# A change to a kernel

A Trainium2 kernel in raw Bass. Each change is traced through the code before it is run; then its result is given, and at the end why.

## The inputs

From the reference program:

~~~python
kernel_name = 'mk_adj_ffn_d2_adj_256_98c791'
~~~

The reference program's inputs, by name, type and shape:

~~~text
x: float32 [64, 256, 256]
adj: float32 [64, 256, 256]
nodemask: float32 [64, 256]
L0_gnn_W: float32 [256, 256]
L0_gnn_b: float32 [256]
L0_ffn_sW1: float32 [256, 256]
L0_ffn_sb1: float32 [256]
L0_ffn_sW2: float32 [256, 128]
L0_ffn_sb2: float32 [128]
L0_ffn_sW3: float32 [128, 256]
L0_ffn_sb3: float32 [256]
L0_ffn_eW1: float32 [4, 256, 128]
L0_ffn_eb1: float32 [4, 128]
L0_ffn_eW2: float32 [4, 128, 64]
L0_ffn_eb2: float32 [4, 64]
L0_ffn_eW3: float32 [4, 64, 256]
L0_ffn_eb3: float32 [4, 256]
L0_ffn_gW: float32 [256, 4]
L0_ffn_gb: float32 [4]
L1_gnn_W: float32 [256, 256]
L1_gnn_b: float32 [256]
L1_ffn_router_w: float32 [8, 256]
L1_ffn_w1: float32 [8, 256, 256]
L1_ffn_b1: float32 [8, 256]
L1_ffn_w2: float32 [8, 256, 256]
L1_ffn_b2: float32 [8, 256]
~~~

## The kernel

This version passes the check below. Parts that the changes do not touch are left out, as marked.

~~~python
from contextlib import ExitStack
import numpy as np
import concourse.bass as bass
from concourse import mybir
fp32 = mybir.dt.float32
f32r = mybir.dt.float32r
bf16 = mybir.dt.bfloat16
i32 = mybir.dt.int32
ALU = mybir.AluOpType
ACT = mybir.ActivationFunctionType
AX = mybir.AxisListType
P = 128
GRAPHS, N, D = 64, 256, 256
TOK = GRAPHS * N
T = 4
PT = T * P
PAIRS = GRAPHS // 2
RING = 4
KD = D // P
E0, E1 = 4, 8
# ... lines 21 to 23 left out
ROW = D + 5
# ... lines 25 to 62 left out
BANK, USE, HI_USE, USES, HI_USES = {}, {}, {}, [0] * 8, [0] * 8
for _j, _b in JOBS:
    USES[_b] += 1
    BANK[_j], USE[_j] = _b, USES[_b]
# ... lines 67 to 81 left out
def build(nc, a, out):
# ... lines 83 to 85 left out
    with ctx:
        def sem(name):
            return ctx.enter_context(nc.semaphore(name))
        def keep(name, shape, dt=fp32, stack=ctx):
            return stack.enter_context(nc.sbuf_tensor(name, shape, dt))
# ... lines 91 to 101 left out
        rW = keep("rW", [P, KD, E1])
# ... lines 103 to 105 left out
        minus_half = keep("minus_half", [P, 16])
        warm = keep("warm", [P, 1])
        minus_ones = keep("minus_ones", [P, P])
        mask_rows = keep("mask_rows", [P, P])
        mask_cols = keep("mask_cols", [P, P])
# ... lines 111 to 117 stand in the diff
        bstage = keep("bstage", [P, B0_COLS], fp32, stage_stack)
        btmp = keep("btmp", [P, P], f32r, stage_stack)
        ostage = keep("ostage", [16, D], fp32, stage_stack)
# ... lines 121 to 127 left out
        A = ExitStack()
        def ka(name, shape, dt=fp32):
            return keep(name, shape, dt, A)
        xnY = ka("xnY", [P, T, D])
        xThY, xTlY = ka("xThY", [P, KD, PT], f32r), ka("xTlY", [P, KD, PT], f32r)
        ThY, TlY = ka("ThY", [P, T, D], f32r), ka("TlY", [P, T, D], f32r)
        xnB = ka("xnB", [P, T, D])
        xThB, xTlB = ka("xThB", [P, KD, PT], f32r), ka("xTlB", [P, KD, PT], f32r)
        xT3 = ka("xT3", [P, KD, PT])
        st = {q: ka("st" + q, [P, T, 6]) for q in "0123"}
        mv = {q: ka("mv" + q, [P, T, 2]) for q in "0123"}
        vp = {q: ka("vp" + q, [P, 16]) for q in "0123"}
        rs = {q: ka("rs" + q, [P, 16]) for q in "0123"}
        deg, dz, nz = ka("deg", [P, T]), ka("dz", [P, T]), ka("nz", [P, T])
        dsc = [ka(f"dsc_{s}", [P, 3, T]) for s in range(RING)]
        ch = {n: ka("ch_" + n, [P, 2 * T, E1]) for n in ("lg", "key", "ex", "pr", "r1", "oh1", "r2", "oh2", "msk", "w", "c")}
# ... lines 144 to 146 left out
        idx_f = ka("idx_f", [P, 2, T])
# ... lines 148 to 163 left out
        hh, hl = ka("hh", [P, 4, PT], f32r), ka("hl", [P, 4, PT], f32r)
# ... lines 165 to 175 left out
        b2r = kc("b2r", [P, E1 * D], f32r)
        U, UT, V2 = 8, 2, 2
# ... lines 178 to 194 left out
        ps = [ctx.enter_context(nc.psum_tensor(f"bank{b}", [P, 512], fp32)) for b in range(8)]
        bank_full = [sem(f"bank_full{b}") for b in range(8)]
        hi_done = [sem(f"hi_done{b}") for b in range(8)]
        bank_free = [sem(f"bank_free{b}") for b in range(8)]
        w_loaded, w_hi, w_ready = sem("w_loaded"), sem("w_hi"), sem("w_ready")
        mb_kept = sem("mb_kept")
        bias_loaded, rows_in = sem("bias_loaded"), sem("bias_rows_in")
        fold_in = [sem(f"fold_in{i}") for i in range(3)]
        fold_sum, folded = sem("fold_sum"), sem("folded")
        misc = sem("setup_steps")
        x_loaded, adj_loaded = [sem(f"x_loaded{s}") for s in range(RING)], [sem(f"adj_loaded{s}") for s in range(2)]
        deg_ready = sem("deg_ready")
        var_ready = {q: sem("var_ready" + q) for q in "0123"}
        rstd_ready = {q: sem("rstd_ready" + q) for q in "0123"}
# ... lines 209 to 214 stand in the diff
        mask_ready, idx_ready = sem("mask_ready"), sem("idx_ready")
        choice_steps, dz_ready = sem("choice_steps"), sem("dz_ready")
        pow_ready = {q: sem("pow_ready" + q) for q in "0123"}
        st_ready, mv_ready = {q: sem("st_ready" + q) for q in "0123"}, {q: sem("mv_ready" + q) for q in "0123"}
        scattered = [sem(f"scattered{s}") for s in range(2)]
        last_scattered = [sem(f"last_scattered{r}") for r in range(2)]
        counts_ready, padded, table_ready = sem("counts_ready"), sem("padded"), sem("table_ready")
        m_loaded, mw_hi, mw_ready = sem("m_loaded"), sem("mw_hi"), sem("mw_ready")
        mw_loaded = [sem(f"mw_loaded{w}") for w in range(2)]
        b1_loaded, mw_sum, mw_folded = sem("b1_loaded"), sem("mw_sum"), sem("mw_folded")
        slot_used = sem("slot_used")
        g_loaded = [sem(f"g_loaded{u}") for u in range(U)]
        returned = [sem(f"returned{u}") for u in range(U)]
        rows_full, gT_hi, gT_lo = sem("rows_full"), sem("gT_hi"), sem("gT_lo")
        hid_full, hf_ready = sem("hid_full"), sem("hf_ready")
        hidT_full, hT_hi, hT_lo = sem("hidT_full"), sem("hT_hi"), sem("hT_lo")
        out_full, y_scaled, y_ready, sel_ready = sem("out_full"), sem("y_scaled"), sem("y_ready"), sem("sel_ready")
        dve_setup, act_steps, a_done, b_steps, mb_steps = (sem(n) for n in ("dve_setup", "act_steps", "a_done", "b_steps", "mb_steps"))
        b2_clear = sem("b2_clear")
        mask_turned, mask_loaded, held = sem("mask_turned"), sem("mask_loaded"), sem("held")
        block = ctx.enter_context(nc.Block())
        def val(n, per, k):
            turn, a_turn, first = n
            return first * per + k if a_turn == 0 else turn * (a_turn * per) + (first * per + k)
        def ago(n, d):
            return n[0], n[1], n[2] - d
        def slot(n, ring=RING):
            return n[2] % ring
        def rows_of(n, per, count):
            return bass.ds(val(n, per, 0), count)
        def w0(half, name, lo, cols):
            c0, _ = W0[name]
# ... lines 247 to 258 left out
        def fold_views(i):
            for name, o in fold_places(i):
# ... lines 261 to 263 left out
                else:
                    yield by_k(name), o.unsqueeze(1).to_broadcast([P, KD, BIAS_OF[name][1]])
        def b3(ap, n):
            return ap.unsqueeze(2).to_broadcast([P, T, n])
        def hold(eng):
# ... lines 269 to 276 stand in the diff
                step((None, 0, k))
            with eng.Fori(0, TURNS) as j:
                for u in range(RING):
# ... lines 280 to 283 left out
            return 16 * (n[2] // 2) + 16 if n[1] == 0 else n[0] * (16 * n[1] // 2) + 16 * (n[2] // 2) + 16
        def x_value(n):
            return 16 * (n[2] // RING) + 16 if n[1] == 0 else n[0] * 16 + 16 * (n[2] // RING) + 16
        def scatter_value(n):
            each = 2 * T * 16
            return each * (n[2] // 2) + each if n[1] == 0 else n[0] * (each * n[1] // 2) + each * (n[2] // 2) + each
        def active(n):
            return n[1] != 0 or 0 <= n[2] < PAIRS
        def starts(n):
            return n[2] + 1 < PAIRS if n[1] == 0 else True
        MIXED, LAST = HALF_UNIT // LONG, UNITS // LONG
# ... lines 295 to 318 left out
        def _(sp):
# ... lines 320 to 350 left out
            def keep_biases():
                sp.wait_ge(mb_steps, 1)
                for i, part in enumerate((mb_hi, mb_lo)):
                    sp.dma_start(bias_parts[i], part[:, :].bitcast(fp32)).then_inc(mb_kept, 16)
            def load_experts():
                last = (None, 0, PAIRS - 1)
                sp.wait_ge(bank_free[BANK["O1g1"]], val(last, USES[BANK["O1g1"]], USE["O1g1"] + 1))
                sp.dma_start(b1_row[0:1, :], a["b1"].rearrange("(a e) n -> a (e n)", a=1)).then_inc(b1_loaded, 16)
                for w, name in enumerate(("w1", "w2")):
                    halves = mstage[:, w * HALF_W:(w + 1) * HALF_W].rearrange("p (e k n) -> p e k n", e=E1, k=KD)
                    for e in range(E1):
# ... lines 362 to 368 stand in the diff
                        sp.wait_ge(bank_full[BANK["ATg1"]], val(ago(k, 1), USES[BANK["ATg1"]], USE["ATg1"]))
                        hold(sp)
                        sp.wait_ge(deg_ready, val(ago(k, 1), 1, 1))
                        hold(sp)
                    load_adj(nxt)
                if starts(k):
                    if active(d):
                        sp.wait_ge(xn_ready["3"], val(d, 1, 1))
# ... lines 377 to 383 left out
            sp.wait_ge(counts_ready, 1)
            def fill_up(r):
                for row in loaded(mybir.EngineType.SP, cnt_i, r * E1, E1, E1 * CAP):
                    sp.dma_start(routed[r][bass.ds(row, P), :], fillers).then_inc(padded, 16)
            fill_up(0)
            sp.wait_ge(scattered[0], (PAIRS // 2 + 1) * 2 * T * 16)
            sp.wait_ge(scattered[1], PAIRS // 2 * 2 * T * 16)
            sp.wait_ge(last_scattered[0], T * 16)
            sp.sem_inc(a_done, 1)
            sp.wait_ge(mb_kept, 2 * 16)
            sp.wait_ge(b2_clear, 1)
            for i, row in enumerate((0, 1)):
                sp.dma_start(b2r[row:row + 1, :].bitcast(fp32), bias_parts[i].rearrange("(a e) n -> a (e n)", a=1)).then_inc(m_loaded, 16)
# ... lines 397 to 402 left out
            def second_rank():
                fill_up(1)
                sp.wait_ge(padded, 2 * R * 16)
                sp.wait_ge(last_scattered[1], T * 16)
# ... lines 407 to 412 left out
        def _(act):
# ... lines 414 to 417 left out
            def high(job, n, dst, func=ACT.Copy):
                full(job, n)
                nc.scalar.activation(dst, ps[BANK[job]][:, :], func).then_inc(hi_done[BANK[job]], 1)
            def high_lifted(job, n, dst):
                full(job, n)
                nc.scalar.activation(dst, ps[BANK[job]][:, :], ACT.Copy, bias=LIFT).then_inc(hi_done[BANK[job]], 1)
# ... lines 424 to 441 left out
            def norm(n, q, src, dst):
                act.wait_ge(rstd_ready[q], val(n, 1, 1))
                for t in range(T):
                    ins = nc.scalar.activation(dst[:, t, 0:D], src[:, t, :], ACT.Identity, scale=rs[q][:, t:t + 1], bias=rs[q][:, 12 + t:13 + t])
                ins.then_inc(xn_ready[q], 1)
# ... lines 447 to 451 left out
            def split_high(i):
                lo, hi = W0_SPLIT[i:i + 2]
                if i < 3:
                    act.wait_ge(folded, i + 1)
                else:
                    act.wait_ge(w_loaded, 8 * 16)
                nc.scalar.activation(w0h[:, lo:hi], stage[:, lo:hi], ACT.Copy).then_inc(w_hi, 1)
# ... lines 459 to 464 left out
            def router_in(n, i):
                job = f"xT3k{i}"
                full(job, n)
                nc.scalar.activation(xT3[:, i, :], ps[BANK[job]][:, :], ACT.Copy).then_inc(bank_free[BANK[job]], 1)
            def weights_high(h):
# ... lines 470 to 472 left out
                else:
                    act.wait_ge(mw_folded, 2 * (h - 1))
# ... lines 475 to 482 stand in the diff
                    norm(a, "0", x[0], xnA)
                    split_high(0)
                    lead_rows(a)
                    lead_adj(a)
                if A:
                    act.wait_ge(scale_ready, val(a, 1, 1))
                    high_scaled("T0g0", a, ThA, 0, dsc[slot(a)][:, 0, :])
# ... lines 490 to 535 stand in the diff
                if B:
# ... lines 537 to 543 stand in the diff
                    conv_out("M1", c, 0, dsc[slot(c)][:, 2, :])
                if starts(k):
                    norm(nxt, "0", x[slot(nxt)], xnA)
                if B:
                    expert_out(1, b)
                    for i in range(2):
                        act.wait_ge(gated, val(b, 2, i + 1))
# ... lines 551 to 566 stand in the diff
            act.wait_ge(w_ready, 2)
            row_of = lambda src: (src if len(src.shape) == 1 else src.rearrange("e n -> (e n)")).rearrange("(a n) -> a n", a=1)
            for name, src in (("g0", a["g0b"]), ("g1", a["g1b"]), ("sb1", a["sb1"]), ("gb", a["gb"]), ("eb1", a["eb1"])):
# ... lines 570 to 622 left out
        def _(dve):
            V = nc.vector
            def low(job, n, dst, hi, op=None):
                dve.wait_ge(hi_done[BANK[job]], val(n, HI_USES[BANK[job]], HI_USE[job]))
                bank = ps[BANK[job]]
                if op is None:
                    ins = V.tensor_tensor(dst, bank[:, :], hi, ALU.subtract)
                else:
                    ins = V.scalar_tensor_tensor(out=dst, in0=bank[:, :], scalar=0.0, in1=hi, op0=op, op1=ALU.subtract)
                ins.then_inc(bank_free[BANK[job]], 1)
            def low_lifted(job, n, dst, hi):
                dve.wait_ge(hi_done[BANK[job]], val(n, HI_USES[BANK[job]], HI_USE[job]))
                V.scalar_tensor_tensor(out=dst, in0=ps[BANK[job]][:, :], scalar=LIFT, in1=hi, op0=ALU.add, op1=ALU.subtract)\
                    .then_inc(bank_free[BANK[job]], 1)
# ... lines 637 to 653 left out
            def summed(n, name):
                for q in range(2):
                    job = f"{name}g{q}"
                    dve.wait_ge(bank_free[BANK[job]], val(n, USES[BANK[job]], USE[job] + 1))
            def stats(n, q, src):
# ... lines 659 to 668 left out
                V.tensor_scalar(vp[q][:, 0:T], mv[q][:, :, 1], LN_EPS, None, ALU.add).then_inc(var_ready[q], 1)
            def degree_factors(n):
                dve.wait_ge(deg_ready, val(n, 1, 1))
                V.tensor_scalar(dz[:, :], deg[:, :], 0.0, None, ALU.is_equal).then_inc(dz_ready, 1)
                dve.wait_ge(dz_ready, val(n, 1, 1))
                V.tensor_tensor(vp["0"][:, 4:8], deg[:, :], dz[:, :], ALU.add)
                V.tensor_scalar(nz[:, :], dz[:, :], -1.0, 1.0, ALU.mult, ALU.add)
                V.tensor_scalar(vp["0"][:, 8:12], deg[:, :], 1.0, DEG_EPS, ALU.add, ALU.add).then_inc(var_ready["0"], 1)
            def scales(n):
                dve.wait_ge(rstd_ready["0"], val(n, 1, 1))
                s = slot(n)
# ... lines 680 to 686 stand in the diff
                    k[0] += 1
                    ins.then_inc(choice_steps, 1)
                def settle():
                    dve.wait_ge(choice_steps, val(b, CHOICE_STEPS, k[0]))
# ... lines 691 to 693 left out
                if B:
                    job = "GL"
                    dve.wait_ge(bank_full[BANK[job]], val(b, USES[BANK[job]], USE[job]))
                    gates = ps[BANK[job]][:, 0:T * 2 * E0].rearrange("p (t e) -> p t e", t=T)
                    after(V.tensor_copy(ch["lg"][:, 0:T, 0:E0], gates[:, :, 0:E0]))
                    settle()
                    V.tensor_tensor(ch["lg"][:, 0:T, 0:E0], ch["lg"][:, 0:T, 0:E0], gates[:, :, E0:2 * E0], ALU.add).then_inc(bank_free[BANK[job]], 1)
# ... lines 701 to 715 left out
                V.tensor_scalar(ch["key"][:, :, :], ch["r1"][:, :, :], KEY_FLOOR, None, ALU.max).then_inc(shift_ready, 1)
# ... lines 717 to 748 left out
                after(V.tensor_tensor(ch["pr"][:, :, :], ch["ex"][:, :, :], b8(cs["rs"][:, :]), ALU.mult))
# ... lines 750 to 766 left out
                if B:
# ... lines 768 to 771 left out
                    V.tensor_tensor(cb[:, :, 8:12], ch["c"][:, 0:T, 0:E0], cb[:, :, 0:4].bitcast(fp32), ALU.subtract).then_inc(cb_ready, 1)
                else:
                    V.sem_inc(choice_steps, 2)
# ... lines 775 to 790 stand in the diff
                    after(V.tensor_tensor(rt["pos"][:, :, :], ps[BANK[job]][:, 0:T * R].rearrange("p (t e) -> p t e", t=T),
                                          base[:, :].unsqueeze(1).to_broadcast([P, T, R]), ALU.add))
                    settle()
                    after(V.tensor_tensor(rt["q1"][:, :, :], rt["pos"][:, :, 0:E1], ch["oh1"][:, T:2 * T, :], ALU.mult))
# ... lines 795 to 810 stand in the diff
                for ins in [V.scalar_tensor_tensor(out=w, in0=sums, scalar=1.0 / (LIFT * D), in1=w, op0=ALU.mult, op1=ALU.add)
                            for w, sums in fold_views(i)]:
                    pass
                ins.then_inc(folded, 1)
            def split_low(i):
                lo, hi = W0_SPLIT[i:i + 2]
                dve.wait_ge(w_hi, i + 1)
                V.tensor_tensor(w0l[:, lo:hi], stage[:, lo:hi], w0h[:, lo:hi].bitcast(fp32), ALU.subtract).then_inc(w_ready, 1)
# ... lines 819 to 854 left out
            def weights_low(h):
                dve.wait_ge(mw_hi, h + 1)
# ... lines 857 to 911 stand in the diff
                    other_biases()
                    for i in range(1, 4):
                        split_low(i)
                    gate_weights()
# ... lines 916 to 936 stand in the diff
                    for i in range(2):
# ... lines 938 to 940 left out
                        V.tensor_tensor(ps[BANK[job]][:, :], ps[BANK[job]][:, :], ef[:, i, :], ALU.mult).then_inc(gated, 1)
                    for i in range(2):
                        job = f"G{i}"
                        dve.wait_ge(gh_ready, val(b, 2, i + 1))
# ... lines 945 to 950 stand in the diff
                    gated_sum(b, 0)
                if starts(k):
                    scales(nxt)
                    lead_adj(nxt)
                if B:
# ... lines 956 to 964 stand in the diff
            V.memset(ostage[:, :], 0.0).then_inc(w_ready, 1)
            V.memset(minus_half[:, :], -0.5)
            V.memset(ch["lg"][:, :, :], KEY_FLOOR)
# ... lines 968 to 1048 left out
            def finish(t, u, r):
# ... lines 1050 to 1061 left out
                else:
                    dve.wait_ge(sel_ready, n + 1)
                    V.sem_inc(y_ready, 1)
                V.sem_inc(slot_used, 1)
# ... lines 1066 to 1074 left out
            hidden_low(0, 0, 0)
            over_units(dve, unit)
        @block.gpsimd
        def _(pool):
            G = nc.gpsimd
            for s in range(2):
                pool.dma_start(idx_credit[:, 2 * s:2 * s + 2], a["consts"][:, 0:2]).then_inc(scattered[s], 2 * T * 16)
            for u in range(U):
                pool.dma_start(idx_credit[:, 4 + 2 * u:6 + 2 * u], a["consts"][:, 0:2]).then_inc(returned[u], UT * 16)
            pool.wait_ge(dve_setup, 3)
            def power(n, q, cols):
                per = 2 if q == "0" else 1
                pool.wait_ge(var_ready[q], val(n, per, per))
                G.tensor_tensor(rs[q][:, 0:cols], vp[q][:, 0:cols], minus_half[:, 0:cols], ALU.pow).then_inc(pow_ready[q], 1)
                pool.wait_ge(pow_ready[q], val(n, 1, 1))
                G.tensor_tensor(rs[q][:, 12:16], vp[q][:, 12:16], rs[q][:, 0:T], ALU.mult).then_inc(rstd_ready[q], 1)
# ... lines 1091 to 1122 stand in the diff
                pool.wait_ge(y_ready, unit_of(t, u) + (V2 + 1))
                hold(pool)
                q = u % U
                for i in range(UT):
                    at = bass.IndirectOffsetOnAxis(ap=isel[q][:, i, 0:1], axis=0)
# ... lines 1128 to 1130 left out
                    else:
                        G.indirect_dma_start(out=out, out_offset=at, in_=ysb[q][:, i, :], in_offset=None,
                                             bounds_check=TOK - 1, oob_is_err=False, compute_op=ALU.add).then_inc(returned[q], 16)
            def all_returned():
                for u in range(U):
                    turns = HALF_UNIT // U + (1 if u < HALF_UNIT % U else 0)
                    pool.wait_ge(returned[u], (turns + 1) * UT * 16)
            over_units(pool, send_back, all_returned)
        @block.tensor
        def _(pe):
            mm, turn = nc.tensor.matmul, nc.tensor.transpose
            ident = cst[:, C_ID:C_ID + P]
            def free(job, n):
                pe.wait_ge(bank_free[BANK[job]], val(n, USES[BANK[job]], USE[job]))
            def read_out(job, n):
                pe.wait_ge(bank_free[BANK[job]], val(n, USES[BANK[job]], USE[job] + 1))
            def filled(job, ins):
                ins.then_inc(bank_full[BANK[job]], 1)
# ... lines 1149 to 1152 left out
            def W(name, lo, cols):
                return w0(0, name, lo, cols), w0(1, name, lo, cols)
            def transposes(n, name, src, blocks=range(KD)):
                for k in blocks:
                    job = f"{name}k{k}"
                    free(job, n)
                    for t in range(T):
                        ins = turn(ps[BANK[job]][:, t * P:(t + 1) * P], src[:, t, k * P:(k + 1) * P], ident)
                    filled(job, ins)
            def linear(n, name, xt, h, l, w, graphs=range(2)):
# ... lines 1163 to 1188 left out
            def dense(n, job, weights, rights, bias):
                free(job, n)
                o = ps[BANK[job]][:, :]
                if bias is not None:
                    mm(o, brow[:, bias:bias + P], ones_r[:, :], start=True, stop=False)
                for k, (w, x_) in enumerate(zip(weights, rights)):
                    ins = mm3(o, w, x_, bias is None and k == 0, k == len(weights) - 1)
                filled(job, ins)
            def experts_in(n, i):
                e_blocks = [W("eW1", i * D + k * EH1, EH1) for k in range(KD)]
                dense(n, f"E1e{i}", e_blocks, [(xThB[:, k, :], xTlB[:, k, :]) for k in range(KD)], None)
            def experts_mid(n, i):
                for e in range(2):
                    read_out(f"E1e{2 * i + e}", n)
                dense(n, f"EP{i}", [W("eW2", (2 * i + e) * P, P) for e in range(2)], [H[(2 * (i + 1) + e) % 4] for e in range(2)], None)
            H = [(hh[:, m, :], hl[:, m, :]) for m in range(4)]
# ... lines 1205 to 1224 left out
            def expert_sums(first, end):
                pe.wait_ge(b1_loaded, 16)
                pe.wait_ge(mw_loaded[0], 16 * E1)
                for h in range(first, end):
                    pe.wait_ge(bank_free[h], USES[h] * PAIRS + 1)
                    two = mstage[:, h * HALF_W // 4:(h + 1) * HALF_W // 4].rearrange("p (e k n) -> p e k n", e=2, k=KD)
                    mm(ps[h][:, :], ones_r[0:1, 0:P].bitcast(fp32), b1_row[0:1, h * 2 * D:(h + 1) * 2 * D], start=True, stop=False)
                    for k in range(KD):
# ... lines 1233 to 1240 stand in the diff
                    pe.wait_ge(w_ready, 3)
                if k[1] == 0 and k[2] == 1:
                    pe.wait_ge(w_ready, 7)
                if A:
                    linear(a, "T0", "xT0", xThA, xTlA, "g0", (0,))
# ... lines 1246 to 1261 stand in the diff
                    job = "GL"
                    free(job, b)
                    for t in range(T):
                        o = ps[BANK[job]][:, t * 2 * E0:(t + 1) * 2 * E0]
                        for i in range(KD):
                            cols = slice(t * P, (t + 1) * P)
# ... lines 1268 to 1305 stand in the diff
                    mm(bank[:, R:T * R], tri_b[:, :], mb[:, 1:T, :], start=False, stop=False)
# ... lines 1307 to 1312 stand in the diff
                    free(job, b)
                    for t in range(T):
# ... lines 1315 to 1318 left out
                if B:
                    experts_mid(b, 1)
                    read_out("CBT", b)
                    for i in range(2):
                        job = f"G{i}"
                        free(job, b)
# ... lines 1325 to 1331 stand in the diff
                    if not B:
                        lead_adj(nxt)
                if B:
# ... lines 1335 to 1447 left out
~~~

## The check

Each version is built for the chip and then run in the instruction-level simulator with its race detector on. The run must end, and the outputs must be finite and agree with the reference within bounds. A version can fail by a data race, a semaphore race, a deadlock, NaN or inf, wrong values, a read of memory that it has not written, or a refusal by the build. The simulator fills memory that was never written with NaN and refuses most reads of bytes that still belong to an earlier tile. The race detector takes semaphore waits and drains, with what follows from them, as order. Queue order serves between TensorE's matmuls and transposes, except in the row-tile case below; on another engine it does not order a compute instruction's write after an earlier compute instruction's read, whatever the distance. It also counts as data races, when nothing orders them, two engines on one PSUM bank and 32-partition quadrant, reads included; two matmuls from different row tiles of one tiling mode into one bank and quadrant; and two Pool instructions in which different Q7 cores both read or both write the same 16 partitions, the cores being counted from each operand's start partition. A wait on an engine's compute instruction covers its earlier compute instructions. Most reads of SBUF or PSUM bytes last written under another tensor's name are refused, padding included.

## Change 1, to the kernel above

~~~diff
--- before.py
+++ after.py
@@ -111,7 +111,7 @@
         idx_credit = keep("idx_credit", [P, 4 + 16])
         cnt_i = keep("cnt_i", [P, 3 * R], i32)
         cnt_f = keep("cnt_f", [P, 4 * R])
-        pay = [keep(f"pay_{s}", [P, T, ROW]) for s in range(2)]
+        pay = [keep(f"pay_{s}", [P, T, ROW]) for s in range(RING)]
         idx = [keep(f"idx_{s}", [P, 2, T], i32) for s in range(2)]
         stage_stack = ExitStack()
         stage = keep("stage", [P, W0_COLS], fp32, stage_stack)
@@ -209,6 +209,7 @@
         xn_ready = {q: sem("xn_ready" + q) for q in "0123"}
         nb_steps = sem("power_steps")
         scale_ready = sem("scale_ready")
+        row_scaled = sem("row_scaled")
         conv_scaled = {n: sem("conv_scaled" + n) for n in ("M0", "M1")}
         shift_ready, exp_ready, diff_ready, exp2_ready, cb_ready = (sem(s) for s in ("shift_ready", "exp_ready", "diff_ready", "exp2_ready", "cb_ready"))
         gated, gh_ready = sem("gated"), sem("gh_ready")
@@ -269,8 +270,8 @@
             eng.sem_inc(held, 1)
         def loaded(engine, table, first, count, most):
             return nc.values_load_multi_w_load_instructions(table[0:1, bass.ds(first, count)], engines=(engine,), min_val=0, max_val=most)[1]
-        STEPS = PAIRS + RING - 1
-        FIRST = RING
+        STEPS = PAIRS + RING
+        FIRST = RING + 1
         TURNS = (PAIRS - 1 - FIRST) // RING
         def over_steps(eng, step):
             for k in range(FIRST):
@@ -362,7 +363,7 @@
                         sp.dma_start(halves[:, e, :, :], kp(a[name][e])).then_inc(mw_loaded[w], 16)
             def step(k):
                 d, nxt = ago(k, 3), ago(k, -1)
-                if k[1] == 0 and k[2] == STEPS - 2:
+                if k[1] == 0 and k[2] == STEPS - 3:
                     load_experts()
                 if starts(k):
                     if k[1] != 0 or k[2] >= 1:
@@ -475,8 +476,8 @@
                     cols = slice((h - 2) * HALF_W // 2, (h - 1) * HALF_W // 2)
                 nc.scalar.activation(w1h[:, cols], mstage[:, cols], ACT.Copy).then_inc(mw_hi, 1)
             def step(k):
-                a, b, c, d, nxt = k, ago(k, 1), ago(k, 2), ago(k, 3), ago(k, -1)
-                A, B, C_, D_ = active(a), active(b), active(c), active(d)
+                a, b, c, d, e, nxt = k, ago(k, 1), ago(k, 2), ago(k, 3), ago(k, 4), ago(k, -1)
+                A, B, C_, D_, E_ = active(a), active(b), active(c), active(d), active(e)
                 last = k[1] == 0 and k[2] == STEPS - 1
                 if k[1] == 0 and k[2] == 0:
                     act.wait_ge(x_loaded[0], 16)
@@ -490,46 +491,43 @@
                 if B:
                     for i in range(KD):
                         high_lifted(f"xT1k{i}", b, xThB[:, i, :])
-                if D_:
-                    router_in(d, 0)
                 if A:
                     high_scaled("T0g1", a, ThA, 1, dsc[slot(a)][:, 0, :])
+                if C_:
+                    norm(c, "2", x[slot(c)], xnY)
                 if D_:
-                    router_in(d, 1)
+                    if d[1] != 0 or d[2] >= RING:
+                        act.wait_ge(scattered[slot(d, 2)], scatter_value(ago(d, 2)))
+                    norm(d, "3", x[slot(d)], pay[slot(d)])
+                if B or E_:
+                    act.wait_ge(shift_ready, val(b, 1, 1))
+                    nc.scalar.activation(ch["ex"][:, :, :], ch["key"][:, :, :], ACT.Exp).then_inc(exp_ready, 1)
+                if B:
+                    for m in range(2):
+                        high(f"S1m{m}", b, hh[:, m, :], ACT.Relu)
                 if starts(k):
                     degrees(nxt)
+                if B or E_:
+                    act.wait_ge(diff_ready, val(b, 1, 1))
+                    nc.scalar.activation(ch["pr"][:, 0:T, :], ch["w"][:, 0:T, :], ACT.Exp).then_inc(exp2_ready, 1)
                 if C_:
-                    norm(c, "2", x[slot(c)], xnY)
-                if B or D_:
-                    act.wait_ge(shift_ready, val(b, 1, 1))
-                    nc.scalar.activation(ch["ex"][:, :, :], ch["key"][:, :, :], ACT.Exp).then_inc(exp_ready, 1)
-                if B:
-                    for m in range(2):
-                        high(f"S1m{m}", b, hh[:, m, :], ACT.Relu)
+                    for i in range(KD):
+                        high_lifted(f"xT2k{i}", c, xThY[:, i, :])
                 if A:
                     for q in range(2):
                         conv_out("M0", a, q, dsc[slot(a)][:, 0, :])
-                    if k[1] == 0 and k[2] == 0:
-                        for i in range(1, 4):
-                            split_high(i)
-                if C_:
-                    for i in range(KD):
-                        high_lifted(f"xT2k{i}", c, xThY[:, i, :])
+                if k[1] == 0 and k[2] == 0:
+                    for i in range(1, 4):
+                        split_high(i)
                 if B:
                     for i in range(2):
                         high(f"E1e{i}", b, hh[:, 2 + i, :], ACT.Relu)
-                if B or D_:
-                    act.wait_ge(diff_ready, val(b, 1, 1))
-                    nc.scalar.activation(ch["pr"][:, 0:T, :], ch["w"][:, 0:T, :], ACT.Exp).then_inc(exp2_ready, 1)
+                if D_:
+                    router_in(d, 0)
                 if B:
                     high("S2", b, s2h[:, :], ACT.Relu)
-                if A:
-                    if k[1] == 0 and k[2] == 0:
-                        act.wait_ge(w_ready, 7)
-                        act.wait_ge(mb_kept, 2 * 16)
-                    norm(a, "1", x[slot(a)], xnB)
-                if last:
-                    nc.scalar.activation(warm[:, :], minus_half[:, 0:1], ACT.Gelu)
+                if D_:
+                    router_in(d, 1)
                 if C_:
                     for q in range(2):
                         high_scaled(f"T1g{q}", c, ThY, q, dsc[slot(c)][:, 1, :])
@@ -537,7 +535,6 @@
                     high("E1e2", b, hh[:, 0, :], ACT.Relu)
                     expert_out(0, b)
                     high("E1e3", b, hh[:, 1, :], ACT.Relu)
-                if B:
                     full("CBT", b)
                     nc.scalar.activation(cbT[0:16, :], ps[BANK["CBT"]][0:16, :], ACT.Copy).then_inc(bank_free[BANK["CBT"]], 1)
                 if C_:
@@ -551,16 +548,20 @@
                         nc.scalar.activation(gh[:, i, :], ps[BANK[f"G{i}"]][:, :], ACT.Copy).then_inc(gh_ready, 1)
                 if C_:
                     conv_out("M1", c, 1, dsc[slot(c)][:, 2, :])
-                if k[1] == 0 and k[2] == STEPS - 2:
+                if k[1] == 0 and k[2] == STEPS - 3:
                     weights_high(0)
                     weights_high(1)
+                if last:
+                    nc.scalar.activation(warm[:, :], minus_half[:, 0:1], ACT.Gelu)
                 if starts(k):
                     lead_rows(nxt)
+                if A:
+                    if k[1] == 0 and k[2] == 0:
+                        act.wait_ge(w_ready, 7)
+                        act.wait_ge(mb_kept, 2 * 16)
+                    norm(a, "1", x[slot(a)], xnB)
                 if starts(k):
                     lead_adj(nxt)
-                if C_:
-                    act.wait_ge(scattered[slot(c, 2)], scatter_value(c))
-                    norm(c, "3", x[slot(c)], pay[slot(c, 2)])
             rows = bass.ds(0, PT)
             act.dma_start(adj[0][:, :, :], a["adj"][rows, :].rearrange("(t p) f -> p t f", p=P)).then_inc(adj_loaded[0], 16)
             act.dma_start(x[0][:, :, :], a["x"][rows, :].rearrange("(t p) f -> p t f", p=P)).then_inc(x_loaded[0], 16)
@@ -680,7 +681,7 @@
                 V.tensor_tensor(dsc[s][:, 0, :], rs["0"][:, 4:8], nz[:, :], ALU.mult)
                 V.tensor_copy(dsc[s][:, 1, :], rs["0"][:, 8:12])
                 V.tensor_tensor(dsc[s][:, 2, :], rs["0"][:, 8:12], mask_cols[:, rows_of(n, T, T)], ALU.mult).then_inc(scale_ready, 1)
-            CHOICE_STEPS = 37
+            CHOICE_STEPS = 34
             def choices(b, d, B, D_):
                 k = [0]
                 def after(ins):
@@ -775,16 +776,13 @@
                     k[0] += 2
                 yield "gates"
                 if D_:
-                    s = slot(d, 2)
+                    s, at = slot(d), slot(d, 2)
                     after(V.tensor_tensor(rt["q1"][:, :, :], ch["c"][:, T:2 * T, :], ch["oh1"][:, T:2 * T, :], ALU.mult))
                     after(V.tensor_tensor(rt["q2"][:, :, :], ch["c"][:, T:2 * T, :], ch["oh2"][:, T:2 * T, :], ALU.mult))
                     settle()
                     after(V.reduce_sum(pay[s][:, :, D:D + 1], rt["q1"][:, :, :], axis=AX.X))
                     after(V.reduce_sum(pay[s][:, :, D + 1:D + 2], rt["q2"][:, :, :], axis=AX.X))
                     after(V.tensor_copy(pay[s][:, :, D + 2:D + 3], tok[:, :].unsqueeze(2)))
-                    dve.wait_ge(rstd_ready["3"], val(d, 1, 1))
-                    after(V.tensor_tensor(pay[s][:, :, D + 3:D + 4], vp["3"][:, 0:T].unsqueeze(2), rs["3"][:, 0:T].unsqueeze(2), ALU.mult))
-                    after(V.tensor_copy(pay[s][:, :, D + 4:D + 5], mv["3"][:, :, 0:1]))
                     settle()
                     job = "POS"
                     dve.wait_ge(bank_full[BANK[job]], val(d, USES[BANK[job]], USE[job]))
@@ -795,16 +793,15 @@
                     after(V.tensor_tensor(rt["q2"][:, :, :], rt["pos"][:, :, E1:R], ch["oh2"][:, T:2 * T, :], ALU.mult))
                     V.tensor_tensor(base[:, :], ps[BANK[job]][:, T * R:(T + 1) * R], base[:, :], ALU.add).then_inc(bank_free[BANK[job]], 1)
                     after(V.tensor_scalar(tok[:, :], tok[:, :], float(PT), None, ALU.add))
-                    after(V.tensor_scalar(pay[s][:, :, D + 3:D + 4], pay[s][:, :, D + 3:D + 4], 1.0, None, ALU.add))
                     yield
                     settle()
                     after(V.reduce_sum(idx_f[:, 0, :], rt["q1"][:, :, :], axis=AX.X))
                     after(V.reduce_sum(idx_f[:, 1, :], rt["q2"][:, :, :], axis=AX.X))
                     settle()
-                    V.tensor_copy(idx[s][:, :, :], idx_f[:, :, :]).then_inc(idx_ready, 1)
+                    V.tensor_copy(idx[at][:, :, :], idx_f[:, :, :]).then_inc(idx_ready, 1)
                 else:
-                    V.sem_inc(choice_steps, 14)
-                    k[0] += 14
+                    V.sem_inc(choice_steps, 11)
+                    k[0] += 11
                 assert k[0] == CHOICE_STEPS, k[0]
             def fold(i):
                 dve.wait_ge(fold_sum, i + 1)
@@ -857,55 +854,71 @@
                 lo = HALF_W + h * HALF_W // 2 if h < 2 else (h - 2) * HALF_W // 2
                 cols = slice(lo, lo + HALF_W // 2)
                 V.tensor_tensor(w1l[:, cols], mstage[:, cols], w1h[:, cols].bitcast(fp32), ALU.subtract).then_inc(mw_ready, 1)
+            def row_scales(n):
+                s = slot(n)
+                dve.wait_ge(rstd_ready["3"], val(n, 1, 1))
+                V.tensor_tensor(pay[s][:, :, D + 3:D + 4], vp["3"][:, 0:T].unsqueeze(2), rs["3"][:, 0:T].unsqueeze(2), ALU.mult).then_inc(row_scaled, 1)
+                V.tensor_copy(pay[s][:, :, D + 4:D + 5], mv["3"][:, :, 0:1])
+                dve.wait_ge(row_scaled, val(n, 2, 1))
+                V.tensor_scalar(pay[s][:, :, D + 3:D + 4], pay[s][:, :, D + 3:D + 4], 1.0, None, ALU.add).then_inc(row_scaled, 1)
             def step(k):
-                a, b, c, d, nxt = k, ago(k, 1), ago(k, 2), ago(k, 3), ago(k, -1)
-                A, B, C_, D_ = active(a), active(b), active(c), active(d)
-                if k[1] == 0 and k[2] == STEPS - 1:
-                    dve.wait_ge(rstd_ready["3"], PAIRS)
-                    V.memset(b2r[:, :].bitcast(fp32), 0.0).then_inc(b2_clear, 1)
-                    weights_low(0)
-                    weights_low(1)
-                chain = choices(b, d, B, D_) if B or D_ else iter(())
+                a, b, c, d, e, nxt = k, ago(k, 1), ago(k, 2), ago(k, 3), ago(k, 4), ago(k, -1)
+                A, B, C_, D_, E_ = active(a), active(b), active(c), active(d), active(e)
+                chain = choices(b, e, B, E_) if B or E_ else iter(())
                 go = lambda: next(chain, None)
                 if k[1] == 0 and k[2] == 0:
                     lead_rows(a)
                     lead_adj(a)
+                if C_:
+                    stats(c, "2", x[slot(c)])
+                if B:
+                    for i in range(KD):
+                        low_lifted(f"xT1k{i}", b, xTlB[:, i, :], xThB[:, i, :].bitcast(fp32))
+                if D_:
+                    summed(d, "M1")
+                    stats(d, "3", x[slot(d)])
                 if A:
                     low_scaled("T0g0", a, TlA, ThA, 0, dsc[slot(a)][:, 0, :])
-                if B:
-                    for i in range(KD):
-                        low_lifted(f"xT1k{i}", b, xTlB[:, i, :], xThB[:, i, :].bitcast(fp32))
-                if C_:
-                    stats(c, "2", x[slot(c)])
+                go()
+                go()
                 if A:
                     low_scaled("T0g1", a, TlA, ThA, 1, dsc[slot(a)][:, 0, :])
                 go()
                 go()
                 go()
-                if B:
-                    for m in range(2):
-                        low(f"S1m{m}", b, hl[:, m, :], hh[:, m, :].bitcast(fp32), ALU.max)
+                if D_:
+                    row_scales(d)
                 go()
+                go()
+                if B:
+                    low("S1m0", b, hl[:, 0, :], hh[:, 0, :].bitcast(fp32), ALU.max)
+                go()
+                if B:
+                    low("S1m1", b, hl[:, 1, :], hh[:, 1, :].bitcast(fp32), ALU.max)
                 for i in range(KD):
                     if C_:
                         low_lifted(f"xT2k{i}", c, xTlY[:, i, :], xThY[:, i, :].bitcast(fp32))
-                    go()
+                for mark in chain:
+                    if mark == "gates":
+                        break
                 if A:
                     for q in range(2):
                         residual(a, "M0", q)
-                go()
                 if B:
                     low("E1e0", b, hl[:, 2, :], hh[:, 2, :].bitcast(fp32), ALU.max)
-                go()
+                for _ in chain:
+                    pass
+                if B:
+                    low("E1e1", b, hl[:, 3, :], hh[:, 3, :].bitcast(fp32), ALU.max)
                 if A:
                     summed(a, "M0")
                     stats(a, "1", x[slot(a)])
                 if B:
-                    low("E1e1", b, hl[:, 3, :], hh[:, 3, :].bitcast(fp32), ALU.max)
-                go()
-                if B:
                     low("S2", b, s2l[:, :], s2h[:, :].bitcast(fp32), ALU.max)
-                go()
+                if starts(k):
+                    dve.wait_ge(x_loaded[slot(nxt)], x_value(nxt))
+                    stats(nxt, "0", x[slot(nxt)])
+                    degree_factors(nxt)
                 if k[1] == 0 and k[2] == 0:
                     for i in range(1, 3):
                         fold(i)
@@ -916,21 +929,9 @@
                 for q in range(2):
                     if C_:
                         low_scaled(f"T1g{q}", c, TlY, ThY, q, dsc[slot(c)][:, 1, :])
-                    if q == 0:
-                        go()
-                for mark in chain:
-                    if mark == "gates":
-                        break
-                if B:
-                    low("E1e2", b, hl[:, 0, :], hh[:, 0, :].bitcast(fp32), ALU.max)
-                if starts(k):
-                    dve.wait_ge(x_loaded[slot(nxt)], x_value(nxt))
-                    stats(nxt, "0", x[slot(nxt)])
-                    degree_factors(nxt)
-                if B:
-                    low("E1e3", b, hl[:, 1, :], hh[:, 1, :].bitcast(fp32), ALU.max)
-                for _ in chain:
-                    pass
+                if B:
+                    for i in range(2):
+                        low(f"E1e{2 + i}", b, hl[:, i, :], hh[:, i, :].bitcast(fp32), ALU.max)
                 if C_:
                     residual(c, "M1", 0)
                 if B:
@@ -945,6 +946,11 @@
                         V.tensor_tensor(gl[:, i, :], ps[BANK[job]][:, :], gh[:, i, :].bitcast(fp32), ALU.subtract).then_inc(bank_free[BANK[job]], 1)
                 if C_:
                     residual(c, "M1", 1)
+                if k[1] == 0 and k[2] == STEPS - 2:
+                    dve.wait_ge(rstd_ready["3"], PAIRS)
+                    V.memset(b2r[:, :].bitcast(fp32), 0.0).then_inc(b2_clear, 1)
+                    weights_low(0)
+                    weights_low(1)
                 if starts(k):
                     lead_rows(nxt)
                 if B:
@@ -956,9 +962,6 @@
                     gated_sum(b, 1)
                     for q in range(2):
                         dve.wait_ge(bank_free[BANK[f"O1g{q}"]], val(b, USES[BANK[f"O1g{q}"]], USE[f"O1g{q}"] + 1))
-                if C_:
-                    summed(c, "M1")
-                    stats(c, "3", x[slot(c)])
             c0, n = W0["eW2"]
             V.memset(stage[:, c0:c0 + n], 0.0).then_inc(w_ready, 1)
             V.memset(bstage[:, :], 0.0)
@@ -1091,32 +1094,31 @@
             def send(n):
                 pool.wait_ge(idx_ready, val(n, 1, 1))
                 hold(pool)
-                s = slot(n, 2)
+                s, at = slot(n, 2), slot(n)
                 if n[1] == 0 and n[2] == PAIRS - 1:
                     for i in range(2):
                         for t in range(T):
                             G.indirect_dma_start(out=routed[i], out_offset=bass.IndirectOffsetOnAxis(ap=idx[s][:, i, t:t + 1], axis=0),
-                                                 in_=pay[s][:, t, :], in_offset=None).then_inc(last_scattered[i], 16)
+                                                 in_=pay[at][:, t, :], in_offset=None).then_inc(last_scattered[i], 16)
                     return
                 for t in range(T):
                     for i in range(2):
                         G.indirect_dma_start(out=routed[i], out_offset=bass.IndirectOffsetOnAxis(ap=idx[s][:, i, t:t + 1], axis=0),
-                                             in_=pay[s][:, t, :], in_offset=None).then_inc(scattered[s], 16)
+                                             in_=pay[at][:, t, :], in_offset=None).then_inc(scattered[s], 16)
             def step(k):
-                a, b, c, d, e, nxt = k, ago(k, 1), ago(k, 2), ago(k, 3), ago(k, 4), ago(k, -1)
-                A, B, C_, D_ = active(a), active(b), active(c), active(d)
+                a, c, d, e, sent, nxt = k, ago(k, 2), ago(k, 3), ago(k, 4), ago(k, 5), ago(k, -1)
                 if k[1] == 0 and k[2] == 0:
                     power(a, "0", 12)
-                if C_:
+                if active(c):
                     power(c, "2", T)
-                if active(e):
-                    send(e)
-                if A:
+                if active(d):
+                    power(d, "3", T)
+                if active(sent):
+                    send(sent)
+                if active(a):
                     power(a, "1", T)
                 if starts(k):
                     power(nxt, "0", 12)
-                if C_:
-                    power(c, "3", T)
             over_steps(pool, step)
             send((None, 0, PAIRS - 1))
             def send_back(t, u, r):
@@ -1233,8 +1235,8 @@
                         ins = mm(ps[h][:, :], minus_ones[:, :], two[:, :, k, :], start=False, stop=k == KD - 1)
                     ins.then_inc(mw_sum, 1)
             def step(k):
-                a, b, c, d, nxt = k, ago(k, 1), ago(k, 2), ago(k, 3), ago(k, -1)
-                A, B, C_, D_ = active(a), active(b), active(c), active(d)
+                a, b, c, d, e, nxt = k, ago(k, 1), ago(k, 2), ago(k, 3), ago(k, 4), ago(k, -1)
+                A, B, C_, D_, E_ = active(a), active(b), active(c), active(d), active(e)
                 if k[1] == 0 and k[2] == 0:
                     lead_rows(a)
                     lead_adj(a)
@@ -1246,16 +1248,20 @@
                 if B:
                     pe.wait_ge(xn_ready["1"], val(b, 1, 1))
                     transposes(b, "xT1", xnB)
-                if D_:
-                    pe.wait_ge(xn_ready["3"], val(d, 1, 1))
-                    transposes(d, "xT3", pay[slot(d, 2)], (0,))
                 if A:
                     linear(a, "T0", "xT0", xThA, xTlA, "g0", (1,))
                 if k[1] == 0 and k[2] == 0:
                     column_sums(1)
                     column_sums(2)
-                if D_:
-                    transposes(d, "xT3", pay[slot(d, 2)], (1,))
+                if E_:
+                    for i in range(KD):
+                        read_out(f"xT3k{i}", e)
+                    job = "RL"
+                    free(job, e)
+                    for t in range(T):
+                        for i in range(KD):
+                            ins = mm(ps[BANK[job]][:, t * E1:(t + 1) * E1], xT3[:, i, t * P:(t + 1) * P], rW[:, i, :], start=(i == 0), stop=(i == KD - 1))
+                    filled(job, ins)
                 if B:
                     for i in range(KD):
                         read_out(f"xT1k{i}", b)
@@ -1268,38 +1274,17 @@
                             mm(o, xThB[:, i, cols], gWp[:, i, :], start=(i == 0), stop=False)
                             ins = mm(o[:, 0:E0], xTlB[:, i, cols], gWp[:, i, 0:E0], start=False, stop=(i == KD - 1))
                     filled(job, ins)
-                if D_:
-                    job = "RL"
-                    free(job, d)
-                    for t in range(T):
-                        for i in range(KD):
-                            ins = mm(ps[BANK[job]][:, t * E1:(t + 1) * E1], xT3[:, i, t * P:(t + 1) * P], rW[:, i, :], start=(i == 0), stop=(i == KD - 1))
-                    filled(job, ins)
-                if B:
                     xT = [(xThB[:, i, :], xTlB[:, i, :]) for i in range(KD)]
                     for m in range(2):
                         dense(b, f"S1m{m}", [W("sW1", i * D + m * P, P) for i in range(KD)], xT, None)
+                if k[1] == 0 and k[2] == STEPS - 1:
+                    expert_sums(1, 2)
                 if A:
                     conv(a, slot(a), "M0", ThA, TlA, False)
-                if C_:
-                    pe.wait_ge(xn_ready["2"], val(c, 1, 1))
-                    transposes(c, "xT2", xnY)
-                if B:
-                    experts_in(b, 0)
-                    experts_in(b, 1)
-                    dense(b, "S2", [W("sW2", i * P, P) for i in range(KD)], H[0:2], 0)
-                if C_:
-                    linear(c, "T1", "xT2", xThY, xTlY, "g1")
-                if B:
-                    experts_in(b, 2)
-                    experts_mid(b, 0)
-                    experts_in(b, 3)
-                if k[1] == 0 and k[2] == STEPS - 1:
-                    expert_sums(1, 2)
-                if D_:
+                if E_:
                     job = "POS"
-                    pe.wait_ge(mask_ready, val(d, 1, 1))
-                    free(job, d)
+                    pe.wait_ge(mask_ready, val(e, 1, 1))
+                    free(job, e)
                     bank = ps[BANK[job]]
                     mm(bank[:, 0:R], tri_b[:, :], mb[:, 0, :], start=True, stop=True)
                     mm(bank[:, R:(T + 1) * R], ones_b[:, :], mb[:, 0, :].unsqueeze(1).to_broadcast([P, T, R]), start=True, stop=False)
@@ -1307,6 +1292,25 @@
                     for u in range(1, T):
                         ins = mm(bank[:, (u + 1) * R:(T + 1) * R], ones_b[:, :], mb[:, u, :].unsqueeze(1).to_broadcast([P, T - u, R]), start=False, stop=(u == T - 1))
                     filled(job, ins)
+                if C_:
+                    pe.wait_ge(xn_ready["2"], val(c, 1, 1))
+                    transposes(c, "xT2", xnY)
+                if B:
+                    experts_in(b, 0)
+                    experts_in(b, 1)
+                if D_:
+                    pe.wait_ge(xn_ready["3"], val(d, 1, 1))
+                    transposes(d, "xT3", pay[slot(d)], (0,))
+                if B:
+                    dense(b, "S2", [W("sW2", i * P, P) for i in range(KD)], H[0:2], 0)
+                if D_:
+                    transposes(d, "xT3", pay[slot(d)], (1,))
+                if C_:
+                    linear(c, "T1", "xT2", xThY, xTlY, "g1")
+                if B:
+                    experts_in(b, 2)
+                    experts_mid(b, 0)
+                    experts_in(b, 3)
                 if B:
                     job = "CBT"
                     pe.wait_ge(cb_ready, val(b, 1, 1))
@@ -1325,7 +1329,7 @@
                         filled(job, mm(ps[BANK[job]][:, :], sel_r[:, i * P:(i + 1) * P], cbT[:, :], start=True, stop=True))
                 if C_:
                     conv(c, slot(c), "M1", ThY, TlY, True, (1,))
-                if k[1] == 0 and k[2] == STEPS - 2:
+                if k[1] == 0 and k[2] == STEPS - 3:
                     expert_sums(0, 1)
                 if starts(k):
                     lead_rows(nxt)
~~~

### Trace

1. Hunks in order.
- `pay` goes from 2 to 4 slots of [P, 4, 261] fp32; `idx` stays at 2.
- A new semaphore `row_scaled` is added.
- `STEPS` 35→36, `FIRST` 4→5. `load_experts` is now at `STEPS - 3`.
- ACT: `norm(…, "3", …)` moves from the end of stage c to stage d and writes `pay[slot(d)]`. It waits on `scattered` for `ago(d, 2)`, from d = 4 on. The exps serve B or E_, and `router_in`, `norm "1"` and `weights_high` move.
- DVE: `CHOICE_STEPS` 37→34, and the router chain now runs for e. `row_scales(d)`, `stats "3"` and the low parts move, and `weights_low` is at the end of `STEPS - 2`.
- Pool: `power(d, "3")` is at stage d. `send` is for k-5, reading `pay[slot(n)]` and `idx[slot(n, 2)]`.
- PE: RL and POS are for e, xT3 for d, `expert_sums(0, 1)` at `STEPS - 3`.

2. Loop bounds. `TURNS = (32-1-5)//4 = 6`. Static steps are 0..4, the loop covers 5..28, and the tail is 29..35. Pair 31 has d at step 34, e at step 35, and its send after the steps. In the loop the smallest index is `ago(k, 5)` = 0 and `ago(d, 2)` starts at 0, so no negative slots arise.

3. Chain count. Removed are two `after` calls before POS and one after it: 37-3 = 34 and 14-3 = 11. Both branches agree with the assertion. B or E_ holds for steps 1..35 without a gap, so `val(b, …)` on `shift_ready` and `diff_ready` runs 1..35.

4. Do banks stay in order, with unchanged JOBS? RL, POS and xT3, if they share a bank, now go RL(e), POS(e), xT3(d) within a step, with d = e+1. Per bank that reads xT3(n), RL(n), POS(n), xT3(n+1), the old sequence. For b the order GL, S1, E1, S2 is kept, as is xT2, T1 for c. JOBS itself is left out; no inversion is visible.

5. `xT3` buffer: is it overwritten while RL reads it? PE issues RL(e) before transposing xT3(d), and `router_in(d)` waits on `full`. TensorE matmuls complete in program order, and that wait covers RL. PE's `read_out(xT3, e)` covers the write before the read. This closes.

6. Tail. `rstd_ready["3"]` reaches 32 at step 34, where `power(31, "3")` runs, so the DVE wait before the `b2r` memset can be met. `expert_sums(0, 1)` at step 33 comes with c = 31, as before. The aliasing of phase buffers lies in left-out lines.

7. New `pay` bytes add 2·4·261·4 = 8352 B per partition. The allocation total cannot be formed from what is printed.

8. `row_scaled`: two increments per pair and a wait at `val(n, 2, 1)`. The first increment is from the multiply; the second is issued after the wait. The `+1.0` is therefore ordered behind the multiply. The `mv` copy touches another column. `norm "3"` writes 0:D only. No fault within the function.

9. `pay` under ACT. Pair d reuses the slot of d-4. `scatter_value(d-2)` = 128·((d-2)//2)+128 = 128·(d//2). For d = 4 that is 256: credit 128 plus send(0)'s 128. The number is right if only send(0) can supply it. But send(2) is issued at Pool step 7, the same step as ACT's norm(4), and also increments `scattered[0]`. `send` waits only on `idx_ready`, so send(0) and send(2) may both be in flight. The Trainium skill's DMA page says increments of two DMAs in flight on one semaphore can meet such a wait early. The old wait, `scatter_value(c)`, was for everything sent so far on that parity, before send(c) could be issued. This is a possible semaphore race, first at step 7.

10. `pay` under DVE. `row_scales(4)` at step 7 writes `pay[0]` columns D+3 and D+4, which send(0), issued at Pool step 5, reads. Its own wait is `rstd_ready["3"]`, which shows that Pool issued send(0), not that the DMA has read its source. ACT's norm(4) holds the scatter wait and precedes the exp on ACT's queue, so an `exp_ready` wait in the first five `go()` calls would pass the order on. Those yields are left out, so this place stays undecided.

11. `idx` under DVE. `V.tensor_copy(idx[at][:, :, :], …)` for e at step e+4 overwrites the offsets of send(e-2), which is issued at Pool step e+3. Take e = 2: the write to `idx[0]` is at step 6, with send(0) issued at step 5. What orders completion of send(0) before the write?
- norm(2) at step 5 has d < 4 and no scatter wait.
- norm(3) at step 6 has none either.
- norm(4), the first to wait on `scattered[0]`, is at step 7.
So before that write no printed wait on `scattered[0]` exists.

12. Did the old code have that order? There norm(c, "3") at step c+2 waited for `scatter_value(c)`, meaning send(c-2) complete. PE's xT3 waited on `xn_ready["3"]`, RL and POS followed, and DVE wrote `idx` after POS's `bank_full`. Moving to four `pay` slots weakened the wait to d-4, while `idx` kept two slots. The order `idx` had borrowed is gone.

13. Does Pool order close it? `row_scales(3)` at step 6 waits on Pool's `power(3, "3")`, which follows the issue of send(0). That covers Pool instructions, yet the scatter's completion is signalled only by `scattered[0]`. If the offset read counts only as part of the issuing Pool instruction, this closes; if it belongs to the DMA until completion, it does not. In a middle trip, e = 14 at step 18 overwrites the offsets of send(12), issued at step 17: norm(15) at step 18 waits for the odd parity, and norm(14) at step 17 waited only for send(10). The gap repeats for every pair.

14. Weighing. The earliest exposure is `idx[0]` at step 6: a DVE write against the offset read of an outstanding scatter, ordered by no completion wait. Next come the undecided `pay` columns and the mixed increments on `scattered[0]`, both at step 7. Arithmetic, counts and visible bank order hold. The forecast is a data race on the two-slot `idx`, with the semaphore race as runner-up; a pass would need the offset read tied to Pool issue and scatters completing in queue order.

Verdict before the run: it fails with a data race (chance of passing: 27 in 100).

### Result

The version failed with a semaphore race.

~~~text
SemaphoreRace: Pool (I-8639) increments semaphore 183:scattered0 from 128 to 144 and is not ordered after Activation (I-2985)'s wait for it >= 128, which can be met by Pool (I-8539) (incremented it to 128) and also by Pool (I-8539) (incremented it to 128) and this update: on hardware the wait may pass after either.
~~~

## Trying a fix

Step 9 found this semaphore race on `scattered[0]`, but dated it one pair late. The guard also passes at `d[1] != 0`, so at step 5 Activation (I-2985) for pair 2 waits for 128, the credit; Pool's send(0) (I-8639) takes it to 144, unordered. Step 11's `idx` gap shares the missing wait.

~~~diff
--- before.py
+++ after.py
@@ -777,5 +777,5 @@
                 yield "gates"
                 if D_:
-                    s, at = slot(d), slot(d, 2)
+                    s, at, e_pair = slot(d), slot(d, 2), d
                     after(V.tensor_tensor(rt["q1"][:, :, :], ch["c"][:, T:2 * T, :], ch["oh1"][:, T:2 * T, :], ALU.mult))
                     after(V.tensor_tensor(rt["q2"][:, :, :], ch["c"][:, T:2 * T, :], ch["oh2"][:, T:2 * T, :], ALU.mult))
@@ -799,4 +799,5 @@
                     after(V.reduce_sum(idx_f[:, 1, :], rt["q2"][:, :, :], axis=AX.X))
                     settle()
+                    dve.wait_ge(scattered[at], scatter_value(e_pair))
                     V.tensor_copy(idx[at][:, :, :], idx_f[:, :, :]).then_inc(idx_ready, 1)
                 else:
~~~

`scatter_value(n)` is the credit plus every earlier send of that parity, and send(n) needs `idx_ready`. Its increments thus follow all that Activation's smaller wait counted. The same wait protects `idx` and, one step later in DVE order, `row_scales` on `pay[slot(d)]`. The awaited send is issued one Pool step earlier, so no cycle is visible. The risk is a second fault in the reordered steps, in left-out lines or in the phase buffers. Chance of passing: 66 in 100.

The patched version passed the check.

The pass confirms that the patch cures the reported race; the version was not run on a chip. The wait also orders `idx` and the `row_scales` columns behind the scatters, but no run tested these apart. DVE now cannot rewrite an `idx` slot before send(e-2) has completed, an order that two slots need. "one pair late" is wrong: step 9 named pair 4 at step 7, two pairs after pair 2 at step 5. "smaller" does not fit the racing wait either: Activation's wait for pair d and the new DVE wait before send(d-2) have the same value, `scatter_value` of d-2, which is 128 in the report. Equal is enough, because send(d-2) then follows every increment that Activation's wait counted.

## Why change 1 failed

For a wait for at least a count on a shared DMA semaphore, an increment that it did not count must be ordered after the wait or after the increments that it counted; this is a settled rule of the check. Before the change, `scatter_value(c)` stood before `norm(c, "3")`, and the next same-parity increment was `send(c)`, whose indices depend on that norm's output.

The reported wait guards `pay[2]`, which no scatter yet reads. At pair 4 the same line guards `pay[0]` with 256, while `send(2)` may be in flight beside `send(0)`. The Trainium skill's DMA page says such mixed completions can pass a wait early, so a chip could be harmed (not run).

The trace in hindsight. Step 11 failed: "norm(2) at step 5 has d < 4 and no scatter wait", and the same for `norm(3)`. It read only the second half of `d[1] != 0 or d[2] >= RING`. Step 2 had already put steps 5 and 6 inside the loop, where the first half is true. Step 1 made the same slip with "from d = 4 on", and so did step 11 in calling `norm(4)` the first to wait on `scattered[0]`. The wait of `norm(2)` needs only the start credit, so the order that step 11 missed for `idx` was still missing.

Step 9 found the right mechanism, but began it at pair 4 and step 7, and step 14 repeated that date, called `idx[0]` at step 6 the earliest exposure, and ranked the semaphore race behind it. The reported race is at step 5. Step 9 also left the mixed increments as a possibility, without asking what orders `send(d-2)` after ACT's wait or after the increments which that wait counts. Nothing printed did either.

The fault that step 14 forecast, DVE rewriting two-slot `idx` under an outstanding scatter, is likely real but was not reported. In the patched version a DVE wait on `scattered[at]` stands directly before that write. For the `pay` columns of step 10, the wait made for pair d-2, one DVE step before `row_scales(d)`, covers `send(d-4)`.

To carry over. When a wait on a shared DMA semaphore is moved relative to the sends that increment it, evaluate its guard in both static and loop form from the first loop trip, and check that the next increment is ordered after the wait or after the increments that the wait counts. If it is neither, completions of two DMAs can mix.
